# A change to a kernel

A Trainium2 kernel in raw Bass. Each change is traced through the code before it is run; then its result is given, and at the end why.

## The inputs

From the reference program:

~~~python
kernel_name = 'mk_xattn_ffn_d1_seqx_r4_57d4df'
~~~

The reference program's inputs, by name, type and shape:

~~~text
x: float32 [16, 112, 256]
ctx_1024: float32 [16, 375, 256]
mask_BxS2_ik0: int32 [16, 375]
L0_xattn_Wq: float32 [256, 256]
L0_xattn_bq: float32 [256]
L0_xattn_Wk: float32 [256, 256]
L0_xattn_bk: float32 [256]
L0_xattn_Wv: float32 [256, 256]
L0_xattn_bv: float32 [256]
L0_xattn_Wo: float32 [256, 256]
L0_xattn_bo: float32 [256]
L0_ffn_router_w: float32 [256, 8]
L0_ffn_w1: float32 [8, 256, 512]
L0_ffn_w2: float32 [8, 512, 256]
~~~

## The kernel

This version passes the check below. Parts that the changes do not touch are left out, as marked.

~~~python
from contextlib import ExitStack
import concourse.bass as bass
from concourse import mybir
F32 = mybir.dt.float32
F32R = mybir.dt.float32r
I32 = mybir.dt.int32
ALU = mybir.AluOpType
ACT = mybir.ActivationFunctionType
AX = mybir.AxisListType
P = 128
B, S, D = 16, 112, 256
C = 375
CP = C + 1
H, DK = 16, 16
E, F = 8, 512
KD = D // P
KF = F // P
# ... lines 18 to 21 left out
T = B * S
NT = T // P
# ... lines 24 to 26 left out
TG = 2 * P
NTG = T // TG
TOP = 2
STEPS = T * TOP // TG + E - 1
TP = T + TG
NB = 2 * STEPS
HALF_NT = NT // 2
# ... lines 34 to 41 left out
RINGS = 3
VC = 32
MAGIC = 0x5f3759df
# ... lines 45 to 51 stand in the diff
        self.i, self.off = i, off
        self.par, self.turn, self.n = off % 2, i + off // 2, 2 * i + off
        self.ring, self.lap = off % RINGS, off // RINGS
    def after(self, k):
        return Batch(self.i, self.off + k)
def xattn_moe_kernel(nc, x_rows, x_tiles, ctx_t, mask, wq_t, wk_t, wv_t, wo_t, bq, bk, bv, bo,
                     router_w, w1, w2, out):
    ctx = ExitStack()
    with ctx:
        def sem(name):
            return ctx.enter_context(nc.semaphore(name))
        base = (nc.sbuf_base + 63) // 64 * 64
        cursor = {"at": base, "top": base}
        def sb(name, shape, dt=F32):
            size = 4
            for n in shape[1:]:
                size *= n
            off = cursor["at"]
            cursor["at"] += (size + 63) // 64 * 64
# ... lines 71 to 80 stand in the diff
        bo_b = sb("bo_b", [P, D])
        bq_c = sb("bq_c", [P, KD])
        bk_c = sb("bk_c", [P, KD])
        bv_c = sb("bv_c", [P, KD])
        stats = sb("stats", [P, B, 6])
        moments = sb("moments", [P, B, 2])
        std = sb("std", [P, B])
# ... lines 88 to 97 stand in the diff
        shared = cursor["at"]
        xh = [sb(f"x_t_hi{p}", [P, KD, SG], F32R) for p in range(2)]
        xl = [sb(f"x_t_lo{p}", [P, KD, SG], F32R) for p in range(2)]
        q_end = cursor["at"]
        def expert_buffers(p):
            return (sb(f"w1_hi{p}", [P, KD, F], F32R), sb(f"w1_lo{p}", [P, KD, F], F32R),
                    sb(f"w2_hi{p}", [P, KF, D], F32R), sb(f"w2_lo{p}", [P, KF, D], F32R))
# ... lines 105 to 107 left out
        attn_start = cursor["at"]
# ... lines 109 to 137 left out
        queries_end, cursor["at"] = cursor["at"], xr_at
        ks.append(sb(f"k_stack{RINGS - 1}", [P, HALF, CP], F32R))
        qs.append(sb(f"q_stack{RINGS - 1}", [P, HALF, 2 * S], F32R))
        assert cursor["at"] <= xr_at + 4 * (B * D + KD * SG), "the last ring lies where x and the first q_hi were"
        cursor["at"] = queries_end
# ... lines 143 to 161 stand in the diff
        chosen = sb("chosen_experts", [P, TOP, NT, E])
        of_chosen = sb("of_chosen", [P, TOP, NT, E])
        both = sb("both_experts", [P, NT + 1, E], F32R)
        gcol = [sb(f"gate_col{n}", [P, NT]) for n in range(4)]
        place = sb("place", [P, TOP, NT])
        place_i = sb("place_i", [P, TOP, NT], I32)
        block_i = sb("block_of_i", [P, TOP, NT], I32)
# ... lines 169 to 181 stand in the diff
        rph = sb("router_padded_hi", [P, KD, P], F32R)
        rpl = sb("router_padded_lo", [P, KD, P], F32R)
        logits_t = [sb(f"logits_t{p}", [E, TG]) for p in range(2)]
        zeros = sb("zeros", [P, D])
        ones = sb("ones", [P, P], F32R)
        earlier = sb("earlier", [P, P], F32R)
        block_start = sb("block_start", [P, E, T // TG])
        rows_below = sb("rows_below", [P, E, E])
        step_no = sb("step_no", [1, STEPS, E])
        is_block = sb("is_block", [P, E, T // TG])
        blocks = sb("blocks", [P, E])
        blocks_to = sb("blocks_to", [P, E, E])
        block_end = sb("block_end", [P, E])
        first_row = sb("first_row", [P, E])
# ... lines 196 to 210 stand in the diff
        q_stacked = [sem(f"q_stacked{p}") for p in range(RINGS)]
        mx_stacked = [sem(f"mx_stacked{p}") for p in range(RINGS)]
        q_written = [sem(f"q_written{p}") for p in range(2)]
        bias_in, vo_bias_in, xr_first_in, xr_rest_in, x2_in, rw_in = (sem(n) for n in (
            "bias_in", "vo_bias_in", "xr_first_in", "xr_rest_in", "x2_in", "rw_in"))
        zeros_set, const_set, ident_set, filled = (sem(n) for n in (
            "zeros_set", "const_set", "ident_set", "filled"))
        wh_ready, wl_ready, rw_ready = (sem(n) for n in (
            "wh_ready", "wl_ready", "rw_ready"))
        ch_ready, cl_ready = (sem(n) for n in ("ch_ready", "cl_ready"))
        keep_in = [sem(f"keep_in{p}") for p in range(2)]
        mask_in, mask_pad, masked_set, mask_rows_ready, mask_written = (sem(n) for n in (
            "mask_in", "mask_pad", "masked_set", "mask_rows_ready", "mask_written"))
        kproj_done, kf_ready, kh_ready, kl_ready = (sem(n) for n in (
            "kproj_done", "kf_ready", "kh_ready", "kl_ready"))
        vproj_done, vx_ready = (sem(n) for n in (
            "vproj_done", "vx_ready"))
        smax_done, max_read, maxt_done, mx_ready = (sem(n) for n in (
            "smax_done", "max_read", "maxt_done", "mx_ready"))
        st_done, pf_ready, pv_done = (sem(n) for n in (
            "st_done", "pf_ready", "pv_done"))
        ot_ready, ott_done, rsum_ready, an_ready, at_done = (sem(n) for n in (
            "ot_ready", "ott_done", "rsum_ready", "an_ready", "at_done"))
        th_ready, tl_ready = (sem(n) for n in (
            "th_ready", "tl_ready"))
        stats_ready, mom_ready, std_ready, rstd_ready, xn_ready = (sem(n) for n in (
            "stats_ready", "mom_ready", "std_ready", "rstd_ready", "xn_ready"))
        xt_done, xh_ready, xl_ready = (sem(n) for n in (
            "xt_done", "xh_ready", "xl_ready"))
        qproj_done, qf_ready, qh_ready, ql_ready = (sem(n) for n in (
            "qproj_done", "qf_ready", "qh_ready", "ql_ready"))
        xb_ready, oproj_done, resid_added, chain_step, xn2_ready = (sem(n) for n in (
            "xb_ready", "oproj_done", "resid_added", "chain_step", "xn2_ready"))
        ft_done, fh_ready, fl_ready, route_done = (sem(n) for n in (
            "ft_done", "fh_ready", "fl_ready", "route_done"))
        pads_set, padded, lt_ready, logits_done = (sem(n) for n in (
            "pads_set", "padded", "lt_ready", "logits_done"))
        logits_read, shifted_ready, gate_exp = (sem(n) for n in (
            "logits_read", "shifted_ready", "gate_exp"))
        h_done, hf_ready, hh_ready, hl_ready, w1h_ready, w1l_ready, w2h_ready, w2l_ready = (sem(n) for n in (
# ... lines 251 to 268 stand in the diff
        def has(b):
            return not isinstance(b.n, int) or 0 <= b.n < B
        def is_step(t):
            return not isinstance(t.n, int) or 0 <= t.n < STEPS
        @block.sync
        def _(sp):
            def load_ctx(b):
# ... lines 276 to 278 left out
                for k in range(KD):
                    sp.dma_start(c_raw[b.par][:, k, 0:C], ctx_t[k, :, bass.ds(b.n, 1), :]
                                 .rearrange("p a n -> p (a n)")).then_inc(ctx_in[b.par], 16)
            def load_keep(b):
                if not early(b, 2):
                    sp.wait_ge(kf_ready, KD * (b.n - 1))
                sp.dma_start(keep[b.par][:, :], keep_scratch[bass.ds(b.n, 1), :].to_broadcast([P, CP]))\
                    .then_inc(keep_in[b.par], 16)
            def stack_queries(b):
                if not early(b, RINGS):
                    sp.wait_ge(st_done, QUADS * (b.n - RINGS + 1))
                if b.n >= RINGS - 1:
                    sp.wait_ge(filled, N_FILLS)
                for a in range(2):
                    row = PARTS * DK * a
                    sp.dma_start(qs[b.ring][row:row + PARTS * DK, :, S * a:S * (a + 1)].bitcast(F32),
                                 q_scratch[a, :, :, S * b.n:S * (b.n + 1)]
                                 .rearrange("c (d q) n -> (c d) q n", q=HALF)).then_inc(q_stacked[b.ring], 16)
                sp.dma_start(ks[b.ring][R_MASK:ROWS, :, :].bitcast(F32),
                             mask_scratch[b.n:b.n + 1, :, :].rearrange("a p n -> p a n")
                             .to_broadcast([4, HALF, CP])).then_inc(q_stacked[b.ring], 16)
            def stack_keys(b):
                for c, src in enumerate((kh, kh, kl)):
                    if c != 1:
                        sp.wait_ge((kh_ready, kl_ready)[c // 2], b.n + 1)
                    for a in range(2):
                        row = DK * (PARTS * a + c)
                        sp.dma_start(ks[b.ring][row:row + DK, :, :].bitcast(F32), src[:, a, :].bitcast(F32))\
                            .then_inc(k_stacked[b.ring], 16)
            def stack_max(b):
                for r in range(2):
                    sp.wait_ge(mx_ready, 2 * b.n + r + 1)
                    sp.dma_start(qs[b.ring][R_MAX + r:R_MAX + r + 1, :, :].bitcast(F32)
                                 .rearrange("p q (a n) -> p (q a) n", a=2), mx[:, r, :].bitcast(F32))\
                        .then_inc(mx_stacked[b.ring], 16)
            def turn(b):
# ... lines 315 to 322 left out
            first = Batch(0, 0)
            def load_rows(group, done):
                sp.dma_start(xr[:, group, :], x_rows[group].rearrange("b s d -> s b d")).then_inc(done, 16)
# ... lines 326 to 354 left out
            sp.dma_start(bo_b[:, :], bo.to_broadcast([P, D])).then_inc(vo_bias_in, 16)
# ... lines 356 to 371 left out
            stack_max(first)
            for p in range(2):
                sp.wait_ge(q_written[p], 96 * NG // 2)
            for b in range(B):
                turn(Batch(0, b))
# ... lines 377 to 418 stand in the diff
            for p in range(2):
                last = pool.memset(c_raw[p][:, :, C:CP], 0.0)
            last.then_inc(zeros_set, 1)
# ... lines 422 to 424 left out
            pool.affine_select(out=ident[:, :], in_=ident[:, :], compare_op=ALU.not_equal, fill=1.0, base=0,
                               pattern=[[-1, P]], channel_multiplier=1).then_inc(ident_set, 1)
            pool.wait_ge(ident_set, 2)
            def ctx_low(b):
                pool.wait_ge(ch_ready, b.n + 1)
                pool.tensor_tensor(cl[b.par][:, :, :], c_raw[b.par][:, :, :], ch[b.par][:, :, :].bitcast(F32),
                                   ALU.subtract).then_inc(cl_ready, 1)
            def key_low(b):
                pool.wait_ge(kh_ready, b.n + 1)
                if not early(b, 1):
                    before = b.after(-1)
                    pool.wait_ge(k_stacked[before.ring], 96 * (before.lap + 1))
                pool.tensor_tensor(kl[:, :, :], kf[:, :, :], kh[:, :, :].bitcast(F32), ALU.subtract)\
                    .then_inc(kl_ready, 1)
            def mask_rows():
                pool.wait_ge(mask_in, 16)
                pool.wait_ge(mask_pad, 1)
                pool.tensor_scalar(masked[:, :], m_all[:, :], 0.0, None, ALU.is_equal).then_inc(masked_set, 1)
# ... lines 443 to 463 left out
            first = Batch(0, 0)
# ... lines 465 to 477 left out
            ctx_low(first.after(2))
            query_low(3)
            for p in range(2):
                pool.wait_ge(q_written[p], 96 * NG // 2)
            fill(range(6, N_FILLS))
            pool.iota(numbers_i[:, 0:P], pattern=[[1, P]], base=0, channel_multiplier=0)
# ... lines 484 to 489 stand in the diff
            pool.tensor_copy(numbers[:, :], numbers_i[:, :]).then_inc(numbers_set, 1)
            def turn(b):
                if has(b.after(2)):
# ... lines 493 to 495 left out
            for b in range(B + 1):
                turn(Batch(0, b))
            pool.wait_ge(tl_ready, KD * B)
# ... lines 499 to 502 left out
            pool.memset(zeros[:, :], 0.0).then_inc(tri_set, 1)
            pool.wait_ge(tri_set, 1)
            pool.affine_select(out=earlier[:, :], in_=ones[:, :].bitcast(F32), compare_op=ALU.is_gt, fill=0.0, base=0,
                               pattern=[[1, P]], channel_multiplier=-1).then_inc(tri_set, 1)
            pool.wait_ge(x2_in, 16)
            pool.wait_ge(vo_bias_in, 16)
            for g in range(NTG):
                pair = slice(2 * g, 2 * g + 2)
# ... lines 511 to 518 stand in the diff
                    pool.wait_ge(list_ready, 1)
# ... lines 520 to 542 stand in the diff
                act.wait_ge(aw_in[n], 16)
                act.copy(wh[:, n, :, :], wraw[n]).then_inc(wh_ready, 1)
            def ctx_high(b):
                act.wait_ge(ctx_in[b.par], 32 * (b.turn + 1))
                if early(b, 2):
# ... lines 548 to 550 left out
                act.copy(ch[b.par][:, :, :], c_raw[b.par][:, :, :]).then_inc(ch_ready, 1)
            def key_high(b):
                act.wait_ge(kf_ready, 2 * (b.n + 1))
                if not early(b, 1):
                    before = b.after(-1)
                    act.wait_ge(k_stacked[before.ring], 96 * (before.lap + 1))
                act.copy(kh[:, :, :], kf[:, :, :]).then_inc(kh_ready, 1)
# ... lines 558 to 579 left out
            def out_copy(b):
# ... lines 581 to 583 left out
                act.copy(ot[:, :], ps[:, BK_OUT, 0:QUADS * S]).then_inc(ot_ready, 1)
# ... lines 585 to 591 left out
            def x_high(g):
# ... lines 593 to 595 left out
                act.copy(xh[g % 2][:, :, :], ps[:, 0:2, 0:SG]).then_inc(xh_ready, 1)
            def q_high(g):
# ... lines 598 to 600 left out
                act.copy(qh[g % 2][:, :, :], qf[:, :, :]).then_inc(qh_ready, 1)
            first = Batch(0, 0)
# ... lines 603 to 629 left out
            act.copy(rwh[:, :, :], rw_raw[:, :, :]).then_inc(rw_ready, 1)
            def turn(b):
# ... lines 632 to 648 left out
                if has(before):
                    attn_high(before)
                if has(b):
# ... lines 652 to 657 stand in the diff
                    act.wait_ge(route_done, g - 1)
                act.copy(fh[g % 2][:, :, :], ps[:, BK_T + g % 2, :].rearrange("p (k n) -> p k n", k=KD))\
                    .then_inc(fh_ready, 1)
            def rows_high(t):
                act.wait_ge(rt_done, t.n + 1)
                if not early(t, 2):
                    act.wait_ge(h_done, t.n - 1)
# ... lines 665 to 674 stand in the diff
                    act.wait_ge(hl_ready, t.n - 1)
                    act.wait_ge(y_done, t.n - 1)
                src = ps[:, 2 * t.par:2 * t.par + 2, :].rearrange("p a (b n) -> p (a b) n", b=2)
# ... lines 678 to 687 stand in the diff
                    rows_high(t.after(1))
# ... lines 689 to 694 stand in the diff
                    act.wait_ge(logits_done, g - 1)
                act.copy(logits_t[g % 2][:, :], ps[0:E, BK_LT, 0:TG]).then_inc(lt_ready, 1)
            for g in range(NTG):
                flat_high(g)
                if g >= 1:
                    copy_logits_t(g - 1)
# ... lines 701 to 708 stand in the diff
                dve.wait_ge(wh_ready, n + 1)
                dve.tensor_tensor(wl[:, n, :, :], wraw[n], wh[:, n, :, :].bitcast(F32), ALU.subtract)\
                    .then_inc(wl_ready, 1)
            def keys(b, t):
                if t == 0:
                    dve.wait_ge(keep_in[b.par], 16 * (b.turn + 1))
                    if not early(b, 1):
                        dve.wait_ge(kl_ready, b.n)
                dve.wait_ge(kproj_done, 2 * b.n + t + 1)
                dve.scalar_tensor_tensor(out=kf[:, t, :], in0=ps[:, BK_KV + t, 0:CP], scalar=bk_c[:, t:t + 1],
                                         in1=keep[b.par][:, :], op0=ALU.add, op1=ALU.mult).then_inc(kf_ready, 1)
            def attn_low(b):
                dve.wait_ge(th_ready, KD * (b.n + 1))
                for k in range(KD):
                    col = slice(S * b.n, S * (b.n + 1))
                    dve.scalar_tensor_tensor(out=tl[:, k, col], in0=ps[:, BK_AT, S * k:S * (k + 1)],
                                             scalar=bv_c[:, k:k + 1], in1=th[:, k, col].bitcast(F32),
                                             op0=ALU.add, op1=ALU.subtract).then_inc(tl_ready, 1)
# ... lines 727 to 733 left out
            def max_rows(b):
                dve.wait_ge(maxt_done, b.n + 1)
                if not early(b, 1):
                    before = b.after(-1)
                    dve.wait_ge(mx_stacked[before.ring], 32 * (before.lap + 1))
# ... lines 739 to 742 left out
            def normalise(b):
# ... lines 744 to 750 left out
                dve.tensor_tensor(ah[:, :].rearrange("p (a q d) -> p q a d", a=2, q=HALF), o[:, :, :, 0:DK],
                                  rsum[:, :].rearrange("p (q a b) -> p q a b", a=2, b=1)
                                  .to_broadcast([S, HALF, 2, DK]), ALU.mult).then_inc(an_ready, 1)
            first = Batch(0, 0)
# ... lines 755 to 765 left out
            def normalise_x(g):
# ... lines 767 to 770 left out
                for b in range(GB * g, GB * (g + 1)):
                    dve.tensor_scalar(xr[:, b, :], xr[:, b, :], moments[0:S, b, 0:1], rstd[0:S, b:b + 1],
                                      ALU.subtract, ALU.mult).then_inc(xn_ready, 1)
            def x_low(g):
                dve.wait_ge(xh_ready, g + 1)
                dve.tensor_tensor(xl[g % 2][:, :, :], ps[:, 0:2, 0:SG], xh[g % 2][:, :, :].bitcast(F32),
                                  ALU.subtract).then_inc(xl_ready, 1)
            def queries(g):
                for t in range(KD):
# ... lines 780 to 782 left out
                    dve.tensor_scalar(qf[:, t, :], ps[:, (2, BK_OUT)[t], 0:SG], bq_c[:, t:t + 1], DK ** -0.5,
                                      ALU.add, ALU.mult).then_inc(qf_ready, 1)
# ... lines 785 to 818 left out
            def turn(b):
# ... lines 820 to 835 left out
            def step(ins):
                n_steps[0] += 1
                ins.then_inc(chain_step, 1)
                dve.wait_ge(chain_step, n_steps[0])
            def residual(g):
                dve.wait_ge(oproj_done, g + 1)
                dve.wait_ge(xb_ready, g + 1)
                dve.tensor_tensor(x2[:, 2 * g:2 * g + 2, :], ps[:, g, :].rearrange("p (n d) -> p n d", n=2),
                                  x2[:, 2 * g:2 * g + 2, :], ALU.add).then_inc(resid_added, 1)
                if g >= 1:
                    row_stats(g - 1)
            def row_stats(g):
                dve.wait_ge(resid_added, g + 1)
# ... lines 849 to 873 left out
            def flat_low(g):
                dve.wait_ge(fh_ready, g + 1)
                dve.tensor_tensor(fl[g % 2][:, :, :], ps[:, BK_T + g % 2, :].rearrange("p (k n) -> p k n", k=KD),
                                  fh[g % 2][:, :, :].bitcast(F32), ALU.subtract).then_inc(fl_ready, 1)
# ... lines 878 to 887 left out
            def find_first():
                dve.wait_ge(logits_done, NTG)
# ... lines 890 to 926 left out
            def by_block(src):
                return src[:, :, :].rearrange("p c (n a) -> p c n a", a=1).to_broadcast([P, TOP, NT, NB])
            def token_blocks():
                dve.wait_ge(numbers_set, 2)
                step(dve.tensor_tensor(is_its_block[:, :, :, :], by_block(block_of),
                                       block_no.rearrange("p (c n a) -> p c n a", c=1, n=1)
                                       .to_broadcast([P, TOP, NT, NB]), ALU.is_equal))
                dve.tensor_tensor(block_token[:, :, :, :], is_its_block[:, :, :, :],
                                  token_no.rearrange("p (c n a) -> p c n a", c=1, a=1)
                                  .to_broadcast([P, TOP, NT, NB]), ALU.mult).then_inc(token_blocks_ready, 1)
            def places_in_block(c, half):
                tiles = slice(HALF_NT * half, HALF_NT * (half + 1))
                dve.tensor_tensor(is_place[:, c, tiles, :],
# ... lines 940 to 960 stand in the diff
                step(dve.tensor_tensor(passed[:, :, :], block_end[0:1, :].rearrange("p (a e) -> p a e", a=1)
                                       .to_broadcast([1, STEPS, E]), step_no[:, :, :], ALU.is_le))
                step(dve.tensor_reduce(step_expert[:, :], passed[:, :, :], AX.X, ALU.add))
                step(dve.tensor_scalar(step_expert[:, :], step_expert[:, :], float(E - 1), None, ALU.min))
                dve.tensor_copy(expert_of[:, :], step_expert[:, :]).then_inc(table_ready, 1)
            def weigh():
                dve.wait_ge(gate_exp, 1)
                step(dve.tensor_reduce(c0[:, :], expd[:, :, :], AX.X, ALU.add))
                step(dve.reciprocal(c1[:, :], c0[:, :]))
                step(dve.tensor_tensor(t0[:, :, :], expd[:, :, :], wide2(c1), ALU.mult))
                step(dve.tensor_tensor(t1[:, :, :], t0[:, :, :], both[:, 0:NT, :].bitcast(F32), ALU.mult))
                step(dve.tensor_reduce(c2[:, :], t1[:, :, :], AX.X, ALU.add))
                step(dve.tensor_scalar(c3[:, :], c2[:, :], GATE_EPS, None, ALU.max))
                step(dve.reciprocal(c0[:, :], c3[:, :]))
# ... lines 975 to 1013 stand in the diff
                if e:
                    dve.memset(rows_below[:, e, 0:e], float(TG))
                dve.memset(rows_below[:, e, e:E], 0.0)
            for n in range(STEPS):
                last = dve.memset(step_no[:, n, :], float(n))
# ... lines 1019 to 1029 left out
            for g in range(NTG):
                flat_low(g)
                if g + 2 < NTG:
# ... lines 1033 to 1051 stand in the diff
                for n, (lhs, rhs) in enumerate(terms):
                    last = pe.matmul(o, lhs, rhs, start=n == 0, stop=n == len(terms) - 1)
                return last
# ... lines 1055 to 1083 left out
            def head_scores(b, turns):
                for s in turns:
                    if s == 0:
                        pe.wait_ge(q_stacked[b.ring], 48 * (b.lap + 1))
                        pe.wait_ge(k_stacked[b.ring], 96 * (b.lap + 1))
# ... lines 1089 to 1092 left out
                    elif s == 1 and not early(b, 3):
                        pe.wait_ge(tl_ready, KD * (b.n - 2))
                    a, q = s % 2, s // 2
                    pe.matmul(ps[0:S, BK_MAX + a, 0:CP], qs[b.ring][0:R_MAX, q, S * a:S * (a + 1)],
                              ks[b.ring][0:R_MAX, q, :], start=True, stop=True).then_inc(smax_done, 1)
# ... lines 1098 to 1100 left out
            def quad_scores(b, j):
                if j == 0:
                    pe.wait_ge(mx_stacked[b.ring], 32 * (b.lap + 1))
# ... lines 1104 to 1132 left out
            def attn_transpose(b):
                pe.wait_ge(an_ready, b.n + 1)
                if not has(b.after(2)):
                    pe.wait_ge(tl_ready, KD * b.n)
# ... lines 1137 to 1139 left out
            def turn(b):
# ... lines 1141 to 1147 left out
                def outputs(of, j):
# ... lines 1149 to 1185 left out
            first = Batch(0, 0)
# ... lines 1187 to 1262 left out
            def rank():
# ... lines 1264 to 1268 left out
                for n in range(NT):
                    last = pe.matmul(ps[:, BK_RANK, (n + 1) * E:wide].rearrange("p (n e) -> p n e", e=E), ones[:, :],
                                     both[:, n:n + 1, :].to_broadcast([P, NT - n, E]), start=False, stop=n == NT - 1)
# ... lines 1272 to 1290 stand in the diff
                    pe.wait_ge(rl_ready, t.n - 1)
                for k in range(KD):
                    for a in range(2):
                        last = pe.transpose(ps[:, BK_T + t.par, TG * k + P * a:TG * k + P * (a + 1)],
                                            rows[t.ring][:, a, k * P:(k + 1) * P], ident[:, :])
                last.then_inc(rt_done, 1)
            def hidden(t):
                pe.wait_ge(rl_ready, t.n + 1)
                pe.wait_ge(w1l_ready, t.n + 1)
                if not early(t, 2):
                    pe.wait_ge(hh_ready, t.n - 1)
                for f in range(KF):
                    c = slice(f * P, (f + 1) * P)
                    last = product(ps[:, 2 * t.par + f // 2, TG * (f % 2):TG * (f % 2 + 1)],
                                   [(w[t.par][:, k, c], x[t.par][:, k, :]) for k in range(KD)
                                    for w, x in ((w1h, fh), (w1l, fh), (w1h, fl))])
                last.then_inc(h_done, 1)
            def expert_out(t):
# ... lines 1309 to 1315 stand in the diff
                                   [(x[t.par][:, f, m], w[t.par][:, f, :]) for f in range(KF)
                                    for x, w in ((hh, w2h), (hh, w2l), (hl, w2h))])
                last.then_inc(y_done, 1)
            def step(t):
                if is_step(t):
                    hidden(t)
                if is_step(t.after(1)):
                    rows_transpose(t.after(1))
                if is_step(t.after(-1)):
                    expert_out(t.after(-1))
            pe.wait_ge(wl_ready, 4)
            pe.wait_ge(th_ready, KD * B)
            pe.wait_ge(tl_ready, KD * B)
# ... lines 1329 to 1381 left out
~~~

## The check

Each version is built for the chip and then run in the instruction-level simulator with its race detector on. The run must end, and the outputs must be finite and agree with the reference within bounds. A version can fail by a data race, a semaphore race, a deadlock, NaN or inf, wrong values, a read of memory that it has not written, or a refusal by the build. The simulator fills memory that was never written with NaN and refuses most reads of bytes that still belong to an earlier tile.

## Change 1, to the kernel above

~~~diff
--- before.py
+++ after.py
@@ -45,7 +45,8 @@
 BK_ST, BK_MAX, BK_KV, BK_OUT = 0, 3, 5, 7
 BK_AT = BK_MAX + 1
 BK_T, BK_LT, BK_L, BK_RANK, BK_Y = 6, 5, 4, 6, 4
-BK_TOKEN, BK_WEIGHT = 7, 5
+BK_TOKEN = 7
+SPARE_SLOTS = T * TOP
 N_FILLS = 8
 class Batch:
     def __init__(self, i, off):
@@ -71,10 +72,14 @@
             cursor["top"] = max(cursor["top"], cursor["at"])
             return nc.alloc_sbuf_tensor_at(name, shape, dt, offset=off)
         ident = sb("ident", [P, P])
+        hidden_at = cursor["at"]
         th = sb("attn_t_hi", [P, KD, T], F32R)
         tl = sb("attn_t_lo", [P, KD, T], F32R)
+        hidden_end = cursor["at"]
+        expert_odd_at = cursor["at"]
         wh = sb("attn_w_hi", [P, 4, KD, D], F32R)
         wl = sb("attn_w_lo", [P, 4, KD, D], F32R)
+        expert_odd_end = cursor["at"]
         rw_raw = sb("router_raw", [P, KD, E])
         rwh = sb("router_hi", [P, KD, E], F32R)
         rwl = sb("router_lo", [P, KD, E], F32R)
@@ -88,10 +93,12 @@
         rstd = sb("rstd", [P, B])
         pos = sb("gate_pos", [P, NT, E])
         eps_c = sb("eps_c", [P, 1])
-        numbers_i = sb("numbers_i", [P, P + 2 * NB + NT], I32)
-        numbers = sb("numbers", [P, P + 2 * NB + NT])
+        numbers_i = sb("numbers_i", [P, P + 3 * NB + NT], I32)
+        numbers = sb("numbers", [P, P + 3 * NB + NT])
         place_no, block_no = numbers[:, 0:P], numbers[:, P:P + NB]
         token_no, spare_no = numbers[:, P + NB:P + NB + NT], numbers[:, P + NB + NT:P + 2 * NB + NT]
+        spare_slot_no = numbers[:, P + 2 * NB + NT:P + 3 * NB + NT]
+        rows_at = cursor["at"]
         w_raw0 = sb("w1_raw0", [P, KD, F]), sb("w2_raw0", [P, KF, D])
         wraw = [w_raw0[0][:, 0:2, 0:256], w_raw0[0][:, 0:2, 256:512],
                 w_raw0[1][:, 0:2, :], w_raw0[1][:, 2:4, :]]
@@ -143,19 +150,27 @@
         cursor["at"] = attn_start
         x2 = sb("x2", [P, NT, D])
         assert cursor["at"] <= attn_start + 6 * KD * CP * 4, "x2 lies where the context's parts were"
-        hidden_at = cursor["at"]
+        w1_all = sb("w1_all", [P, E, KD * F])
+        w2_all = sb("w2_all", [P, E, KF * D])
+        weights_end, cursor["at"] = cursor["at"], rows_at
+        rows = [sb(f"rows{p}", [P, 2, D]) for p in range(RINGS)]
+        assert cursor["at"] <= shared, "the gathered rows lie where the first raw weights were"
+        cursor["at"] = hidden_at
         hf = [sb(f"h_f32{p}", [P, KF, TG]) for p in range(2)]
         hh = [sb(f"h_hi{p}", [P, KF, TG], F32R) for p in range(2)]
         hl = [sb(f"h_lo{p}", [P, KF, TG], F32R) for p in range(2)]
-        hidden_end, cursor["at"] = cursor["at"], hidden_at
+        assert cursor["at"] <= hidden_end, "the hidden rows lie where the transposed attention was"
+        cursor["at"] = hidden_at
         is_place = sb("is_place", [P, TOP, NT, P], F32R)
         is_its_block = sb("is_its_block", [P, TOP, NT, NB])
         block_token = sb("block_token", [P, TOP, NT, NB], F32R)
         assert cursor["at"] <= hidden_end, "the lists are made where the hidden rows come"
-        cursor["at"] = hidden_end
+        cursor["at"] = attn_start + 4 * NT * D
+        y_back = [sb(f"y_back{c}", [P, NT, D]) for c in range(TOP)]
+        assert cursor["at"] <= weights_end, "the outputs come back where the experts' raw weights were"
+        cursor["at"] = weights_end
         fh = [sb(f"flat_t_hi{p}", [P, KD, TG], F32R) for p in range(2)]
         fl = [sb(f"flat_t_lo{p}", [P, KD, TG], F32R) for p in range(2)]
-        rows = [sb(f"rows{p}", [P, 2, D]) for p in range(RINGS)]
         yo = [sb(f"y_out{p}", [P, 2, D]) for p in range(2)]
         xn2 = sb("xn2", [P, NT, D])
         gates = [sb(f"gate{n}", [P, NT, E]) for n in range(7)]
@@ -169,13 +184,14 @@
         block_of = sb("block_of", [P, TOP, NT])
         in_block = sb("in_block", [P, TOP, NT])
         weight = sb("weight", [P, TOP, NT])
-        weight_hi = sb("weight_hi", [P, TOP, NT], F32R)
-        weight_lo = sb("weight_lo", [P, TOP, NT], F32R)
-        block_weight = sb("block_weight", [P, TOP, NT, 2, NB], F32R)
+        first_listed = sb("first_listed", [P, NB])
+        listed = sb("listed", [P, NB])
         spare = sb("spare", [P, NB])
         token_i = sb("token_of_row", [P, NB], I32)
-        row_weight = sb("weight_of_row", [P, NB])
-        row_weight_lo = sb("weight_lo_of_row", [P, NB])
+        second_base = sb("second_base", [P, NB])
+        slot_base = sb("slot_base", [P, NB])
+        spare_slot = sb("spare_slot", [P, NB])
+        slot_i = sb("slot_of_row", [P, NB], I32)
         nw = [sb(f"newton{n}", [P, NT]) for n in range(4)]
         st2 = sb("stats2", [P, NT, 6])
         mo2 = sb("moments2", [P, NT, 2])
@@ -196,15 +212,16 @@
         passed = sb("passed", [1, STEPS, E])
         step_expert = sb("step_expert", [1, STEPS])
         expert_of = sb("expert_of_step", [1, STEPS], I32)
-        w_raw = w_raw0, (sb("w1_raw1", [P, KD, F]), sb("w2_raw1", [P, KF, D]))
+        cursor["at"] = expert_odd_at
         w1h, w1l, w2h, w2l = zip(expert_even, expert_buffers(1))
+        assert cursor["at"] <= expert_odd_end, "the odd steps' weights lie where the attention's were"
         assert cursor["top"] <= nc.sbuf_usable_end, (cursor, nc.sbuf_usable_end)
         ps = ctx.enter_context(nc.psum_tensor("ps", [P, 8, 512], F32))
         mask_scratch = nc.dram_tensor("mask_scratch", [B, 4, CP], F32).ap()
         keep_scratch = nc.dram_tensor("keep_scratch", [B, CP], F32).ap()
         q_scratch = nc.dram_tensor("q_scratch", [KD, PARTS, P, T], F32).ap()
         xn_rows = nc.dram_tensor("xn_rows", [TP, D], F32).ap()
-        total = nc.dram_tensor("total", [TP, D], F32).ap()
+        y_rows = nc.dram_tensor("y_rows", [TOP * T + NB * P, D], F32).ap()
         aw_in = [sem(f"aw_in{n}") for n in range(4)]
         ctx_in = [sem(f"ctx_in{p}") for p in range(2)]
         k_stacked = [sem(f"k_stacked{p}") for p in range(RINGS)]
@@ -251,18 +268,18 @@
             "h_done", "hf_ready", "hh_ready", "hl_ready", "w1h_ready", "w1l_ready", "w2h_ready", "w2l_ready"))
         consts_set, tri_set, both_ready, ranked, table_ready = (sem(n) for n in (
             "consts_set", "tri_set", "both_ready", "ranked", "table_ready"))
-        numbers_set, xn_written, total_written = (sem(n) for n in (
-            "numbers_set", "xn_written", "total_written"))
-        token_blocks_ready, weight_blocks_ready, places_ready = (sem(n) for n in (
-            "token_blocks_ready", "weight_blocks_ready", "places_ready"))
-        tokens_listed, weights_listed, list_ready = (sem(n) for n in (
-            "tokens_listed", "weights_listed", "list_ready"))
+        numbers_set, xn_written = (sem(n) for n in (
+            "numbers_set", "xn_written"))
+        token_blocks_ready, places_ready = (sem(n) for n in (
+            "token_blocks_ready", "places_ready"))
+        tokens_listed, list_ready, slots_ready = (sem(n) for n in (
+            "tokens_listed", "list_ready", "slots_ready"))
         rt_done, rh_ready, rl_ready = (sem(n) for n in ("rt_done", "rh_ready", "rl_ready"))
-        y_done, y_copied, y_added, out_written = (sem(n) for n in (
-            "y_done", "y_copied", "y_added", "out_written"))
+        y_done, y_copied, y_scattered, first_added, out_ready, out_written = (sem(n) for n in (
+            "y_done", "y_copied", "y_scattered", "first_added", "out_ready", "out_written"))
+        y_in = [sem(f"y_in{g}") for g in range(NTG)]
         rows_in = [sem(f"rows_in{p}") for p in range(RINGS)]
-        w1_in = [sem(f"w1_in{p}") for p in range(2)]
-        w2_in = [sem(f"w2_in{p}") for p in range(2)]
+        w1_in, w2_in = (sem(n) for n in ("w1_in", "w2_in"))
         block = ctx.enter_context(nc.Block())
         def early(b, n):
             return isinstance(b.n, int) and b.n < n
@@ -377,42 +394,19 @@
             sp.wait_ge(vproj_done, 2 * B)
             sp.dma_start(x2[:, :, :], x_tiles.rearrange("n p d -> p n d")).then_inc(x2_in, 16)
             sp.wait_ge(tri_set, 1)
-            for rows_of, done in ((xn_rows, xn_written), (total, total_written)):
-                sp.dma_start(rows_of[T:TP, :].rearrange("(p n) d -> p n d", n=2),
-                             zeros[:, :].rearrange("p (a d) -> p a d", a=1).to_broadcast([P, 2, D])).then_inc(done, 16)
-            def token_rows(rows_of, g):
-                return rows_of[g * TG:(g + 1) * TG, :].rearrange("(n p) d -> p n d", p=P)
-            for g in range(NTG):
-                sp.wait_ge(resid_added, g + 1)
-                sp.dma_start(token_rows(total, g), x2[:, 2 * g:2 * g + 2, :]).then_inc(total_written, 16)
+            sp.dma_start(xn_rows[T:TP, :].rearrange("(p n) d -> p n d", n=2),
+                         zeros[:, :].rearrange("p (a d) -> p a d", a=1).to_broadcast([P, 2, D])).then_inc(xn_written, 16)
             for g in range(NTG):
                 sp.wait_ge(xn2_ready, g + 1)
-                sp.dma_start(token_rows(xn_rows, g), xn2[:, 2 * g:2 * g + 2, :]).then_inc(xn_written, 16)
-            sp.wait_ge(table_ready, 1)
-            def load_w(t, part, w, low_ready, arrived):
-                e = sp.value_load(expert_of[0:1, t.n:t.n + 1], min_val=0, max_val=E - 1)
-                if not early(t, 2):
-                    sp.wait_ge(low_ready, t.n - 1)
-                sp.dma_start(w_raw[t.par][part][:, :, :], w[bass.ds(e, 1), :, :, :].rearrange("a k p n -> p (a k) n"))\
-                    .then_inc(arrived[t.par], 16)
-            def load_w1(t):
-                load_w(t, 0, w1, w1l_ready, w1_in)
-            def load_w2(t):
-                load_w(t, 1, w2, w2l_ready, w2_in)
-            def step(t):
-                if is_step(t.after(2)):
-                    load_w1(t.after(2))
-                if is_step(t.after(1)):
-                    load_w2(t.after(1))
-            zeroth = Batch(0, 0)
-            load_w1(zeroth)
-            load_w2(zeroth)
-            load_w1(zeroth.after(1))
-            for n in range(STEPS - 1):
-                step(Batch(0, n))
-            sp.wait_ge(y_added, 16 * 2 * STEPS)
-            sp.dma_start(out, total[0:T, :].rearrange("(n p) d -> n p d", p=P)).then_inc(out_written, 16)
-            sp.wait_ge(out_written, 16)
+                sp.dma_start(xn_rows[g * TG:(g + 1) * TG, :].rearrange("(n p) d -> p n d", p=P),
+                             xn2[:, 2 * g:2 * g + 2, :]).then_inc(xn_written, 16)
+            sp.wait_ge(y_scattered, 16 * 2 * STEPS)
+            for g in range(NTG):
+                for c in range(TOP):
+                    sp.dma_start(y_back[c][:, 2 * g:2 * g + 2, :],
+                                 y_rows[c * T + g * TG:c * T + (g + 1) * TG, :].rearrange("(n p) d -> p n d", p=P))\
+                        .then_inc(y_in[g], 16)
+            sp.wait_ge(out_written, 16 * NTG)
         @block.gpsimd
         def _(pool):
             pool.memset(m_all[:, C:CP], 0).then_inc(mask_pad, 1)
@@ -484,6 +478,8 @@
             pool.iota(numbers_i[:, P:P + NB], pattern=[[1, NB]], base=0, channel_multiplier=0)
             pool.iota(numbers_i[:, P + NB:P + NB + NT], pattern=[[P, NT]], base=1, channel_multiplier=1)
             pool.iota(numbers_i[:, P + NB + NT:P + 2 * NB + NT], pattern=[[0, STEPS], [P, 2]], base=T + 1,
+                      channel_multiplier=1)
+            pool.iota(numbers_i[:, P + 2 * NB + NT:P + 3 * NB + NT], pattern=[[P, NB]], base=SPARE_SLOTS + 1,
                       channel_multiplier=1)\
                 .then_inc(numbers_set, 1)
             pool.wait_ge(numbers_set, 1)
@@ -511,8 +507,8 @@
                 pool.tensor_tensor(x2[:, pair, :], x2[:, pair, :],
                                    bo_b[:, :].rearrange("p (a n) -> p a n", a=1).to_broadcast([P, 2, D]),
                                    ALU.add).then_inc(xb_ready, 1)
-            def token_of(t, a):
-                return bass.IndirectOffsetOnAxis(ap=token_i[:, 2 * t.n + a:2 * t.n + a + 1], axis=0)
+            def row_of(index, t, a):
+                return bass.IndirectOffsetOnAxis(ap=index[:, 2 * t.n + a:2 * t.n + a + 1], axis=0)
             def gather_rows(t):
                 if early(t, 1):
                     pool.wait_ge(xn_written, 16 * (NTG + 1))
@@ -520,23 +516,21 @@
                 if not early(t, RINGS):
                     pool.wait_ge(rt_done, t.n - RINGS + 1)
                 for a in range(2):
-                    pool.indirect_dma_start(rows[t.ring][:, a, :], None, xn_rows, token_of(t, a))\
+                    pool.indirect_dma_start(rows[t.ring][:, a, :], None, xn_rows, row_of(token_i, t, a))\
                         .then_inc(rows_in[t.ring], 16)
-            def add_rows(t):
-                pool.wait_ge(y_copied, 2 * (t.n + 1))
+            def scatter_outputs(t):
                 if early(t, 1):
-                    pool.wait_ge(total_written, 16 * (NTG + 1))
-                else:
-                    pool.wait_ge(y_added, 16 * 2 * t.n)
+                    pool.wait_ge(slots_ready, 1)
+                pool.wait_ge(y_copied, t.n + 1)
                 for a in range(2):
-                    pool.indirect_dma_start(total, token_of(t, a), yo[t.par][:, a, :], None, compute_op=ALU.add)\
-                        .then_inc(y_added, 16)
+                    pool.indirect_dma_start(y_rows, row_of(slot_i, t, a), yo[t.par][:, a, :], None)\
+                        .then_inc(y_scattered, 16)
             for n in range(-RINGS, STEPS + 1):
                 t = Batch(0, n)
                 if is_step(t.after(RINGS)):
                     gather_rows(t.after(RINGS))
                 if is_step(t.after(-1)):
-                    add_rows(t.after(-1))
+                    scatter_outputs(t.after(-1))
         @block.scalar
         def _(act):
             def attn_weight(n):
@@ -652,6 +646,11 @@
                     exps(b, 3)
             for b in range(B + 1):
                 turn(Batch(0, b))
+            act.wait_ge(tl_ready, KD * B)
+            for w, w_all, arrived in ((w1, w1_all, w1_in), (w2, w2_all, w2_in)):
+                for e in range(E):
+                    act.dma_start(w_all[:, e, :].rearrange("p (k n) -> p k n", k=w.shape[1]),
+                                  w[e].rearrange("k p n -> p k n")).then_inc(arrived, 16)
             def flat_high(g):
                 act.wait_ge(ft_done, g + 1)
                 if g >= 2:
@@ -665,10 +664,12 @@
                 act.copy(fh[t.par][:, :, :], ps[:, BK_T + t.par, :].rearrange("p (k n) -> p k n", k=KD))\
                     .then_inc(rh_ready, 1)
             def w1_high(t):
-                act.wait_ge(w1_in[t.par], 16 * (t.turn + 1))
+                if early(t, 1):
+                    act.wait_ge(w1_in, 16 * E)
                 if not early(t, 2):
                     act.wait_ge(h_done, t.n - 1)
-                act.copy(w1h[t.par][:, :, :], w_raw[t.par][0][:, :, :]).then_inc(w1h_ready, 1)
+                act.copy(w1h[t.par][:, :, :], w1_all[:, bass.ds(experts[t.n], 1), :]
+                         .rearrange("p a (k n) -> p (a k) n", k=KD)).then_inc(w1h_ready, 1)
             def silu(t):
                 act.wait_ge(h_done, t.n + 1)
                 if not early(t, 2):
@@ -678,10 +679,18 @@
                 act.activation(hf[t.par][:, :, :], src, ACT.Silu).then_inc(hf_ready, 1)
                 act.activation(hh[t.par][:, :, :], src, ACT.Silu).then_inc(hh_ready, 1)
             def w2_high(t):
-                act.wait_ge(w2_in[t.par], 16 * (t.turn + 1))
+                if early(t, 1):
+                    act.wait_ge(w2_in, 16 * E)
                 if not early(t, 2):
                     act.wait_ge(y_done, t.n - 1)
-                act.copy(w2h[t.par][:, :, :], w_raw[t.par][1][:, :, :]).then_inc(w2h_ready, 1)
+                act.copy(w2h[t.par][:, :, :], w2_all[:, bass.ds(experts[t.n], 1), :]
+                         .rearrange("p a (k n) -> p (a k) n", k=KF)).then_inc(w2h_ready, 1)
+            def copy_y(t):
+                act.wait_ge(y_done, t.n + 1)
+                if not early(t, 2):
+                    act.wait_ge(y_scattered, 16 * 2 * (t.n - 1))
+                act.copy(yo[t.par][:, :, :], ps[:, BK_Y + t.par, :].rearrange("p (a n) -> p a n", a=2))\
+                    .then_inc(y_copied, 1)
             def step(t):
                 if is_step(t.after(1)):
                     w1_high(t.after(1))
@@ -689,6 +698,8 @@
                 if is_step(t):
                     silu(t)
                     w2_high(t)
+                if is_step(t.after(-1)):
+                    copy_y(t.after(-1))
             def copy_logits_t(g):
                 act.wait_ge(route_done, g + 1)
                 if g >= 2:
@@ -701,8 +712,14 @@
             copy_logits_t(NTG - 1)
             act.wait_ge(shifted_ready, 1)
             act.activation(gates[2][:, :, :], gates[1][:, :, :], ACT.Exp).then_inc(gate_exp, 1)
-            for n in range(-1, STEPS):
+            act.wait_ge(table_ready, 1)
+            experts = [act.value_load(expert_of[0:1, n:n + 1], min_val=0, max_val=E - 1) for n in range(STEPS)]
+            for n in range(-1, STEPS + 1):
                 step(Batch(0, n))
+            for g in range(NTG):
+                act.wait_ge(out_ready, 2 * (g + 1))
+                act.dma_start(out[2 * g:2 * g + 2, :, :].rearrange("n p d -> p n d"), x2[:, 2 * g:2 * g + 2, :])\
+                    .then_inc(out_written, 16)
         @block.vector
         def _(dve):
             def attn_weight_low(n):
@@ -940,21 +957,21 @@
                                   in_block[:, c, tiles].rearrange("p (n a) -> p n a", a=1).to_broadcast([P, HALF_NT, P]),
                                   place_no.rearrange("p (n a) -> p n a", n=1).to_broadcast([P, HALF_NT, P]),
                                   ALU.is_equal).then_inc(places_ready, 1)
-            def weight_blocks(part):
-                dve.tensor_tensor(block_weight[:, :, :, part, :], is_its_block[:, :, :, :],
-                                  by_block((weight_hi, weight_lo)[part]).bitcast(F32), ALU.mult)\
-                    .then_inc(weight_blocks_ready, 1)
             def list_tokens():
                 dve.wait_ge(tokens_listed, 1)
-                listed = ps[:, BK_TOKEN, 0:NB]
-                step(dve.scalar_tensor_tensor(out=spare[:, :], in0=listed, scalar=0.0, in1=spare_no,
+                step(dve.tensor_copy(first_listed[:, :], ps[:, BK_TOKEN, 0:NB]))
+                step(dve.tensor_tensor(listed[:, :], ps[:, BK_TOKEN, NB:2 * NB], first_listed[:, :], ALU.add))
+                step(dve.scalar_tensor_tensor(out=spare[:, :], in0=listed[:, :], scalar=0.0, in1=spare_no,
                                               op0=ALU.is_equal, op1=ALU.mult))
-                dve.scalar_tensor_tensor(out=token_i[:, :], in0=listed, scalar=-1.0, in1=spare[:, :],
+                dve.scalar_tensor_tensor(out=token_i[:, :], in0=listed[:, :], scalar=-1.0, in1=spare[:, :],
                                          op0=ALU.add, op1=ALU.add).then_inc(list_ready, 1)
-            def list_weights():
-                dve.wait_ge(weights_listed, 1)
-                step(dve.tensor_copy(row_weight_lo[:, :], ps[:, BK_WEIGHT, NB:2 * NB]))
-                step(dve.tensor_tensor(row_weight[:, :], ps[:, BK_WEIGHT, 0:NB], row_weight_lo[:, :], ALU.add))
+            def list_slots():
+                dve.tensor_scalar(second_base[:, :], ps[:, BK_TOKEN, NB:2 * NB], 0.0, float(T), ALU.is_gt, ALU.mult)
+                step(dve.scalar_tensor_tensor(out=spare_slot[:, :], in0=listed[:, :], scalar=0.0, in1=spare_slot_no,
+                                              op0=ALU.is_equal, op1=ALU.mult))
+                step(dve.tensor_tensor(slot_base[:, :], second_base[:, :], listed[:, :], ALU.add))
+                dve.scalar_tensor_tensor(out=slot_i[:, :], in0=slot_base[:, :], scalar=-1.0, in1=spare_slot[:, :],
+                                         op0=ALU.add, op1=ALU.add).then_inc(slots_ready, 1)
             def plan_steps():
                 step(dve.scalar_tensor_tensor(out=block_end[:, :], in0=first_row[:, :], scalar=1.0 / TG, in1=blocks[:, :],
                                               op0=ALU.mult, op1=ALU.add))
@@ -975,39 +992,32 @@
                 step(dve.tensor_tensor(cw[:, :, :], t1[:, :, :], wide2(c0), ALU.mult))
                 step(dve.tensor_tensor(of_chosen[:, :, :, :], each_choice(cw), chosen[:, :, :, :], ALU.mult))
                 step(dve.tensor_reduce(weight[:, :, :], of_chosen[:, :, :, :], AX.X, ALU.add))
-                step(dve.tensor_copy(weight_hi[:, :, :], weight[:, :, :]))
-                step(dve.tensor_tensor(weight_lo[:, :, :], weight[:, :, :], weight_hi[:, :, :].bitcast(F32), ALU.subtract))
             def rows_low(t):
                 dve.wait_ge(rh_ready, t.n + 1)
                 dve.tensor_tensor(fl[t.par][:, :, :], ps[:, BK_T + t.par, :].rearrange("p (k n) -> p k n", k=KD),
                                   fh[t.par][:, :, :].bitcast(F32), ALU.subtract).then_inc(rl_ready, 1)
-            def split_low(t, raw, high, low, ready, done):
-                dve.wait_ge(ready, t.n + 1)
-                dve.tensor_tensor(low[t.par][:, :, :], raw[:, :, :], high[t.par][:, :, :].bitcast(F32),
-                                  ALU.subtract).then_inc(done, 1)
+            def w1_low(t):
+                dve.wait_ge(w1h_ready, t.n + 1)
+                dve.tensor_tensor(w1l[t.par][:, :, :], w1_all[:, bass.ds(experts[t.n], 1), :]
+                                  .rearrange("p a (k n) -> p (a k) n", k=KD), w1h[t.par][:, :, :].bitcast(F32),
+                                  ALU.subtract).then_inc(w1l_ready, 1)
+            def w2_low(t):
+                dve.wait_ge(w2h_ready, t.n + 1)
+                dve.tensor_tensor(w2l[t.par][:, :, :], w2_all[:, bass.ds(experts[t.n], 1), :]
+                                  .rearrange("p a (k n) -> p (a k) n", k=KF), w2h[t.par][:, :, :].bitcast(F32),
+                                  ALU.subtract).then_inc(w2l_ready, 1)
             def h_low(t):
                 dve.wait_ge(hh_ready, t.n + 1)
                 dve.tensor_tensor(hl[t.par][:, :, :], hf[t.par][:, :, :], hh[t.par][:, :, :].bitcast(F32),
                                   ALU.subtract).then_inc(hl_ready, 1)
-            def weigh_y(t):
-                if early(t, 1):
-                    list_weights()
-                dve.wait_ge(y_done, t.n + 1)
-                if not early(t, 2):
-                    dve.wait_ge(y_added, 16 * 2 * (t.n - 1))
-                for a in range(2):
-                    dve.tensor_scalar(yo[t.par][:, a, :], ps[:, BK_Y + t.par, D * a:D * (a + 1)],
-                                      row_weight[:, 2 * t.n + a:2 * t.n + a + 1], None, ALU.mult).then_inc(y_copied, 1)
             def expert_step(t):
                 after = t.after(1)
                 if is_step(after):
-                    split_low(after, w_raw[after.par][0], w1h, w1l, w1h_ready, w1l_ready)
+                    w1_low(after)
                     rows_low(after)
-                if is_step(t.after(-1)):
-                    weigh_y(t.after(-1))
                 if is_step(t):
                     h_low(t)
-                    split_low(t, w_raw[t.par][1], w2h, w2l, w2h_ready, w2l_ready)
+                    w2_low(t)
             for b in range(T // TG):
                 dve.memset(block_start[:, :, b:b + 1], float(TG * b))
             for e in range(E):
@@ -1033,19 +1043,29 @@
                     normalise_rows(g + 2)
             find_first()
             find_second()
-            weigh()
             place_rows()
             token_blocks()
             places_in_block(0, 0)
             places_in_block(0, 1)
             plan_steps()
+            dve.wait_ge(table_ready, 1)
+            experts = [dve.value_load(expert_of[0:1, n:n + 1], min_val=0, max_val=E - 1) for n in range(STEPS)]
             places_in_block(1, 0)
             places_in_block(1, 1)
-            weight_blocks(0)
             list_tokens()
-            weight_blocks(1)
+            list_slots()
+            weigh()
             for n in range(-1, STEPS + 1):
                 expert_step(Batch(0, n))
+            for g in range(NTG):
+                dve.wait_ge(y_in[g], 16 * TOP)
+                for c in range(TOP):
+                    if c:
+                        dve.wait_ge(first_added, 2 * (g + 1))
+                    for n in (2 * g, 2 * g + 1):
+                        dve.scalar_tensor_tensor(out=x2[:, n, :], in0=y_back[c][:, n, :], scalar=weight[:, c, n:n + 1],
+                                                 in1=x2[:, n, :], op0=ALU.mult, op1=ALU.add)\
+                            .then_inc((first_added, out_ready)[c], 1)
         @block.tensor
         def _(pe):
             def product(o, terms):
@@ -1272,19 +1292,13 @@
                 last.then_inc(ranked, 1)
             def list_rows():
                 pe.wait_ge(token_blocks_ready, 1)
-                tiles = [(c, n) for c in range(TOP) for n in range(NT)]
-                for c, n in tiles:
-                    if n % HALF_NT == 0:
-                        pe.wait_ge(places_ready, TOP * c + n // HALF_NT + 1)
-                    last = pe.matmul(ps[:, BK_TOKEN, 0:NB], is_place[:, c, n, :], block_token[:, c, n, :],
-                                     start=(c, n) == tiles[0], stop=(c, n) == tiles[-1])
+                for c in range(TOP):
+                    for n in range(NT):
+                        if n % HALF_NT == 0:
+                            pe.wait_ge(places_ready, TOP * c + n // HALF_NT + 1)
+                        last = pe.matmul(ps[:, BK_TOKEN, NB * c:NB * (c + 1)], is_place[:, c, n, :],
+                                         block_token[:, c, n, :], start=n == 0, stop=n == NT - 1)
                 last.then_inc(tokens_listed, 1)
-                pe.wait_ge(weight_blocks_ready, 2)
-                for c, n in tiles:
-                    last = pe.matmul(ps[:, BK_WEIGHT, 0:2 * NB], is_place[:, c, n, :],
-                                     block_weight[:, c, n, :, :].rearrange("p a b -> p (a b)"),
-                                     start=(c, n) == tiles[0], stop=(c, n) == tiles[-1])
-                last.then_inc(weights_listed, 1)
             def rows_transpose(t):
                 pe.wait_ge(rows_in[t.ring], 32 * (t.lap + 1))
                 if not early(t, 2):
@@ -1309,7 +1323,7 @@
                 pe.wait_ge(hl_ready, t.n + 1)
                 pe.wait_ge(w2l_ready, t.n + 1)
                 if not early(t, 2):
-                    pe.wait_ge(y_copied, 2 * (t.n - 1))
+                    pe.wait_ge(y_copied, t.n - 1)
                 for a in range(2):
                     m = slice(a * P, (a + 1) * P)
                     last = product(ps[:, BK_Y + t.par, D * a:D * (a + 1)],
~~~

### Trace

1. The hunks in order.
- Constants: `BK_WEIGHT` goes, `SPARE_SLOTS = T * TOP` comes.
- SBUF: hidden rows and list buffers move onto `th`/`tl`, odd expert weights onto `wh`/`wl`, and `rows` onto `w_raw0`. `w1_all`/`w2_all` follow `x2`, and `y_back` lies over `w1_all`. Slot arrays are added, weight arrays removed.
- DRAM: `total` becomes `y_rows`, `[TOP*T + NB*P, D]`.
- Semaphores: `y_scattered`, `first_added`, `out_ready`, `slots_ready` and `y_in[g]` are new. `w1_in`/`w2_in` become single, and `y_added` goes.
- SP: weight loads go, `y_back` loads come.
- Pool: a third iota; `add_rows` becomes `scatter_outputs`.
- ACT: loads all the weights, reads expert registers, adds `copy_y`, stores `out`.
- DVE: `list_tokens` is rewritten, `list_slots` is new, `weigh` moves later, and the weighting is done at the end.
- PE: two list groups in bank 7; the `y_copied` count changes.

2. Sizes. T = 1792, STEPS = 3584/256 + 7 = 21, NB = 42. `th` + `tl` take 28672 bytes. The hidden rows need 6·4096 = 24576, and the lists need 14336 + 4704 + 4704 = 23744. Odd weights need 4·4096 = 16384, equal to `wh` + `wl`. `rows` needs 6144 of the 8192 of `w_raw0`. `y_back` needs 28672 of the 65536 bytes of weights. The asserts hold. Net growth behind `attn_start` is 40960 more from the later start, less 6144, 9408, 256, 8192 and 16384, plus 768: about 1.3 KiB, and `numbers` adds 256 bytes. The full total needs lines left out; growth is small.

3. Aliasing in time. Does `is_place` overwrite `th` while PE reads it? It is written after `dve.wait_ge(logits_done, NTG)`, and the logits come after the output projection. `w1h[1]` over `wh` is written after `act.wait_ge(table_ready, 1)`, which follows the same wait. `hf` over the lists is written after `h_done`, which PE raises after `list_rows`. `rows` over `w_raw0` is filled after `list_ready`. The weight loads follow `act.wait_ge(tl_ready, KD * B)`, the last attention result. `y_back` is loaded after `sp.wait_ge(y_scattered, 16 * 2 * STEPS)`, past every read of `w1_all`. All of these close.

4. Index values. A listed token holds token + 1, from 1 to 1792. For choice 1, `second_base` = 1792, so the slot is token + 1792. An empty place gets 3585 + 128n + p − 1, at most 3584 + 5248 + 127 = 8959, the last of 8960 rows. Slots are unique, and every row that `y_back` reads (0 to 3583) is written.

5. Bank 7. The two groups run one after the other, columns 0:42 and 42:84. The second start clears bits, not data (the Trainium skill's PSUM page), and the first group adds nothing more, so its sums stay.
Then `list_tokens` raises `list_ready` before `list_slots` reads `ps[:, BK_TOKEN, NB:2 * NB]`. Can `rows_transpose(1)`, which writes bank 7, come too early? PE issues `hidden(0)` before it, and that waits `rl_ready` ≥ 1. DVE raises it in `expert_step(-1)`, after `list_slots`. Closed. `second_base` is followed by a `step` instruction before `slot_base` reads it, and the DVE's wait in `step` for that later instruction's increment covers it.

6. Expert registers. ACT and DVE each hold 21 loaded values. The previous SP code made 42 `value_load` calls. Each reader waits `table_ready` first. ACT waits `w1_in` ≥ 128, the total of eight loads, so no partial count is involved; DVE inherits that through `w1h_ready`.

7. Moved `weigh`. It now reads `expd`, `both` and `chosen` after `place_rows`. Whether `place_rows` reuses one of those buffers stands in lines left out, so this is not decided.

8. Progress. In trip n ACT does `w1_high(n+1)`, `rows_high(n+1)`, `silu(n)`, `w2_high(n)`, `copy_y(n-1)`; PE does `hidden(n)`, `rows_transpose(n+1)`, `expert_out(n-1)`. `expert_out(2)` waits `y_copied` ≥ 1, the copy of step 0 from bank 4. `copy_y(20)` runs at n = 21. Pool's `scatter_outputs(n-1)` follows a gather that needs `rt_done` ≥ n + 1, which PE reaches independently of that scatter. No cycle appears.

9. `yo` reuse. The writer is
`act.wait_ge(y_scattered, 16 * 2 * (t.n - 1))`
before `act.copy(yo[t.par]...)`. The reader is `scatter_outputs`, two DMAs of 16 each per step into the one `y_scattered`. The removed Pool code held `pool.wait_ge(y_added, 16 * 2 * t.n)` before issuing the next step. The new code waits only `y_copied` ≥ t + 1. Does something else order scatter 1 after scatter 0 has landed?

10. By hand: `copy_y(0)` fills `yo[0]`, and Pool issues two DMAs worth 32. `copy_y(1)` has no `y_scattered` wait (`early(t, 2)`), fills `yo[1]`, and raises `y_copied` to 2. Pool passes and issues two more DMAs; the gather between waits only on `rt_done`. Up to 64 increments are then pending. `copy_y(2)` waits for 32, meaning step 0's. Step 1's 32 can supply part of that while a scatter of step 0 still reads `yo[0]`. The middle trip t = 10 is alike: it waits 288, and scatter 9 can contribute beside scatter 8. At t = 20 the wait is 608, with scatter 19 possibly in flight.

11. Could one Pool queue save it? The Trainium skill's DMA page says two DMAs in flight that share one semaphore can meet a wait before the earlier has landed, and that one queue does not order completion. So the wait at 32 can be met by different increments, and the copy over `yo[0]` is not ordered with scatter 0's read. The question is not closed by any printed line.

12. Final combine. `y_in[g]` is one semaphore per group with total 32. `first_added` reaches 2(g+1) before choice 1 is added, and `out_ready` 2(g+1) precedes the store. `out_written` is waited at its total. These close.

13. Ranking. The ambiguous wait on `y_scattered` at t = 2 is the first fault; the same place also gives a possible data race on `yo`, which follows from it. The unseen buffer reuse around `weigh` is only a doubt. The forecast is a semaphore race, with a remaining chance that the simulator treats scatters of one queue as ordered.

Verdict before the run: it fails with a semaphore race (chance of passing: 25 in 100).

### Result

The version failed with a semaphore race.

~~~text
SemaphoreRace: Activation (I-1926) waits for semaphore $212 y_scattered >= 32, which can be met by Pool (I-834) (incremented it to 16), Pool (I-837) (incremented it to 32) and also by Pool (I-848) (incremented it to 48), Pool (I-851) (incremented it to 64): on hardware the wait may pass after either.
~~~

## Trying a fix

Step 10 found this: I-1926 is the copy of step 2, waiting for y_scattered >= 32; Pool's I-834 and I-837 are scatter 0, I-848 and I-851 scatter 1. One semaphore per yo buffer keeps the two apart; a Pool wait would also do, but would serialise the scatters.

~~~diff
--- before.py
+++ after.py
@@ -276,6 +276,7 @@
             "tokens_listed", "list_ready", "slots_ready"))
         rt_done, rh_ready, rl_ready = (sem(n) for n in ("rt_done", "rh_ready", "rl_ready"))
-        y_done, y_copied, y_scattered, first_added, out_ready, out_written = (sem(n) for n in (
-            "y_done", "y_copied", "y_scattered", "first_added", "out_ready", "out_written"))
+        y_done, y_copied, first_added, out_ready, out_written = (sem(n) for n in (
+            "y_done", "y_copied", "first_added", "out_ready", "out_written"))
+        y_scattered = [sem(f"y_scattered{p}") for p in range(2)]
         y_in = [sem(f"y_in{g}") for g in range(NTG)]
         rows_in = [sem(f"rows_in{p}") for p in range(RINGS)]
@@ -401,5 +402,6 @@
                 sp.dma_start(xn_rows[g * TG:(g + 1) * TG, :].rearrange("(n p) d -> p n d", p=P),
                              xn2[:, 2 * g:2 * g + 2, :]).then_inc(xn_written, 16)
-            sp.wait_ge(y_scattered, 16 * 2 * STEPS)
+            for p in range(2):
+                sp.wait_ge(y_scattered[p], 16 * 2 * ((STEPS + 1 - p) // 2))
             for g in range(NTG):
                 for c in range(TOP):
@@ -525,5 +527,5 @@
                 for a in range(2):
                     pool.indirect_dma_start(y_rows, row_of(slot_i, t, a), yo[t.par][:, a, :], None)\
-                        .then_inc(y_scattered, 16)
+                        .then_inc(y_scattered[t.par], 16)
             for n in range(-RINGS, STEPS + 1):
                 t = Batch(0, n)
@@ -689,5 +691,5 @@
                 act.wait_ge(y_done, t.n + 1)
                 if not early(t, 2):
-                    act.wait_ge(y_scattered, 16 * 2 * (t.n - 1))
+                    act.wait_ge(y_scattered[t.par], 16 * 2 * t.turn)
                 act.copy(yo[t.par][:, :, :], ps[:, BK_Y + t.par, :].rearrange("p (a n) -> p a n", a=2))\
                     .then_inc(y_copied, 1)
~~~

Scatter t waits for copy t, which waits for every earlier scatter of its parity, so no later increment can meet that wait. With 21 steps SP waits for 352 and 320, the totals of 11 and 10 scatters. One more semaphore is used. The remaining risk is the final combine or the moved weigh, whose buffers rest on left-out lines. Chance of passing: 85 in 100.

The patched version passed the check.

The run confirms that one `y_scattered` semaphore per `yo` buffer is enough for the check; the patched version was not run on a chip. The patch cures the fault: two steps' scatters may still be in flight together, and nothing that the change set out to do is given up beyond one more semaphore. The final combine and the moved `weigh` now pass too. SP's split wait was not tested apart from the other hunks.

## Why change 1 failed

A wait that counts one step's increments must not be reachable with increments of a later step that nothing orders after the wait or after the increments that it counts. The message reports such a wait, and the Trainium skill's DMA page gives the reason: DMAs in flight that share a semaphore can fill each other's count. Before the change, `pool.wait_ge(y_added, 16 * 2 * t.n)` let each step's adds land before the next were issued. Without that wait a chip could overwrite `yo[0]` while scatter 0 still reads it (not run).

The trace in hindsight. Step 9 asked the deciding question, step 10 reached the values at t = 2, and step 11 rested the finding on the DMA page. The later waits recount to 288 and 608. Step 1 has a false count: it calls the new iota a third, but the code before the change already fills `numbers_i` with four, so the new one is the fifth. This has no bearing on the fault. Step 2's open space total, and step 3's claim for the weight loads over the attention buffers, rested partly on left-out lines. The doubt of step 7 about `weigh` is settled for the simulator only: the patched version keeps that order and passes. The possible `yo` data race named in step 13 has the same cause, and the check finds none in the patched version.

To carry over. When a change drops the wait that kept one step's DMAs from starting before the last step's had landed, check every partial-count wait on their shared semaphore: each increment that it does not count must be ordered after the wait or after the increments that it counts. A semaphore per buffer does this where the buffer's next DMA is issued only after that wait.
